# A change to a kernel

A Trainium2 kernel in raw Bass. Each change is traced through the code before it is run; then its result is given, and at the end why.

## The inputs

From the reference program:

~~~python
kernel_name = 'mk_flamingo_gated_d2_seqx_r4_f47b0b'
~~~

The reference program's inputs, by name, type and shape:

~~~text
x: float32 [8, 256, 256]
ctx_1024: float32 [8, 77, 256]
g_xattn: float32 [2]
g_ffn: float32 [2]
L0_xattn_Wq: float32 [256, 256]
L0_xattn_Wk: float32 [256, 256]
L0_xattn_Wv: float32 [256, 256]
L0_xattn_Wo: float32 [256, 256]
L0_ffn_wg: float32 [256, 8]
L0_ffn_w1: float32 [8, 256, 1024]
L0_ffn_b1: float32 [8, 1024]
L0_ffn_w2: float32 [8, 1024, 256]
L0_ffn_b2: float32 [8, 256]
L1_xattn_Wq: float32 [256, 256]
L1_xattn_bq: float32 [256]
L1_xattn_Wk: float32 [256, 256]
L1_xattn_bk: float32 [256]
L1_xattn_Wv: float32 [256, 256]
L1_xattn_bv: float32 [256]
L1_xattn_Wo: float32 [256, 256]
L1_xattn_bo: float32 [256]
L1_ffn_clip_x: float32 [1]
L1_ffn_clip_down: float32 [1]
L1_ffn_w_gate: float32 [704, 256]
L1_ffn_w_up: float32 [704, 256]
L1_ffn_w_down: float32 [256, 704]
~~~

## The kernel

This version passes the check below. Parts that the changes do not touch are left out, as marked.

~~~python
from contextlib import ExitStack
import numpy as np
import concourse.bass as bass
from concourse import mybir
F32 = mybir.dt.float32
BF16 = mybir.dt.bfloat16
U32 = mybir.dt.uint32
ALU = mybir.AluOpType
ACT = mybir.ActivationFunctionType
AX_X = mybir.AxisListType.X
ABSMAX = bass.bass_isa.ReduceOp.absmax
P = 128
B, TQ, D = 8, 256, 256
TC = 77
H, DH = 16, 16
DK = D // P
NT = B * TQ // P
E, F = 8, 1024
FK = F // P
CAP = B * TQ // E
SLOTS = E * CAP
I = 704
IK = (I + P - 1) // P
# ... lines 24 to 27 left out
QMAX = 127.0
# ... lines 29 to 35 stand in the diff
        self.parity = off % 2
        self.static = isinstance(i, int)
        self.n = 2 * i + off if self.static else i * 2 + off
    def shift(self, k):
        return Round(self.i, self.off + k, self.count)
    @property
    def valid(self):
        return not self.static or 0 <= self.n < self.count
    @property
    def half(self):
        return self.i + self.off // 2
class Stage:
    def __init__(self, sem, per):
        self.sem, self.per = sem, per
    def at(self, r, step=None):
        return r.n * self.per + (self.per if step is None else step)
def rounds(eng, body, count, first, last, lo, hi):
    for n in range(first, 2 * lo):
        body(Round(0, n, count))
    with eng.Fori(lo, hi) as i:
        body(Round(i, 0, count))
        body(Round(i, 1, count))
    for n in range(2 * hi, last + 1):
        body(Round(0, n, count))
def build(nc, a, out):
    with ExitStack() as ctx:
        def sb(name, shape, dt=F32):
            return ctx.enter_context(nc.sbuf_tensor(name, shape, dt))
        def sem(name):
            return ctx.enter_context(nc.semaphore(name))
        def stage(name, per):
            return Stage(sem(name), per)
        def carve(base, shapes):
            at, out = 0, []
            for shape in shapes:
                size = int(np.prod(shape))
                axes = "abcd"[:len(shape)]
                v = base[:, at:at + size]
                if len(shape) > 1:
                    v = v.rearrange(f"p ({' '.join(axes)}) -> p {' '.join(axes)}", **dict(zip(axes, shape)))
                out.append(v)
                at += size
# ... lines 78 to 87 stand in the diff
            (NT, D),
# ... lines 89 to 99 left out
        w0, = carve(w0b, [(4, DK, D)])
# ... lines 101 to 105 left out
        ctxT = sb("ctxT", [P, DK, B * TC])
        ctxb = sb("ctxb", [P, 2, DK, TC])
        wg = sb("wg", [P, DK, E])
        ident = sb("ident", [P, P])
# ... lines 110 to 113 left out
        headmask = sb("headmask", [P, P // DH])
        iota8 = sb("iota8", [P, E])
        iotaT = sb("iotaT", [P, TQ])
        mhalf = sb("mhalf", [P, 2])
        epsc = sb("epsc", [P, 2])
# ... lines 119 to 121 left out
        gates4 = sb("gates4", [P, 4])
# ... lines 123 to 133 left out
        st = sb("st", [P, 2, 6])
        mv = sb("mv", [P, 2, 2])
        vare = sb("vare", [P, 2])
        nmean = sb("nmean", [P, 2])
        nmr = sb("nmr", [P, 2])
        rstd = sb("rstd", [P, 2])
        st2 = sb("st2", [P, 2, 6])
        mv2 = sb("mv2", [P, 2, 2])
        vare2 = sb("vare2", [P, 2])
        nmean2 = sb("nmean2", [P, 2])
        nmr2 = sb("nmr2", [P, 2])
# ... lines 145 to 151 stand in the diff
        topi = sb("topi", [P, 2, 8], U32)
        eidx = sb("eidx", [P, 2, 2])
        ntop = sb("ntop", [P, 2])
        mask = sb("mask", [P, 2, 2, E], BF16)
# ... lines 156 to 168 stand in the diff
        b2 = sb("b2", [P, 2, D])
        dsp = sb("dsp", [P, 2, CAP // P, D])
        dspT = sb("dspT", [P, 2, DK, CAP])
# ... lines 172 to 196 left out
        wqs = (wq0[:], as_wq(ctxT[:].rearrange("p k s -> p (k s)")), as_wq(xn2[:].rearrange("p u t d -> p (u t d)")))
# ... lines 198 to 203 stand in the diff
            "x0", "x1", "w0", "w1a", "ctxT", "small", "b1", "bias", "dft", "idft", "corrm", "wdft", "wnat0", "wnat1", "wnat2")}
# ... lines 205 to 209 left out
        scat = [[sem(f"scattered_{u}{t}") for t in range(2)] for u in range(2)]
        stored = [sem(f"expert_rows_stored_{u}") for u in range(2)]
        gath = [sem(f"gathered_{t % 2}{t // 2}") for t in range(NT)]
        outs = sem("out_stored")
        passed = sem("waits_passed")
# ... lines 215 to 231 stand in the diff
        x2s, ln3, rs3, ap3, x2b = stage("x2", 2), stage("ln3_statistics", 4), stage("ln3_rstd", 4), stage("ln3", 2), stage("x2_bias", 1)
        pXH, eXH, pQF, pr = stage("xn_spectrum", 1), stage("xn_spectrum_copied", 1), stage("q_spectrum", 1), stage("spectra_products", 4)
        pCO, tk, tx, pWT, eWT, pWF, eWF = (stage("correlation", 1), stage("delays", 16), stage("delays_exp", 1), stage("delays_transposed", 1),
# ... lines 235 to 237 left out
        ln4, rs4, ap4, mx4 = stage("ln4_statistics", 4), stage("ln4_rstd", 4), stage("ln4", 2), stage("ln4_max", 1)
# ... lines 239 to 253 left out
        def alone(eng):
            eng.sem_inc(passed, 1)
        def load_gu(eng, m):
            eng.dma_start(wnat[:, 0:IK - 1, :], a["wgu"][m, 0:P * (IK - 1), :].rearrange("(m p) d -> p m d", p=P)).then_inc(ld[f"wnat{m}"], 16)
            eng.dma_start(wnat[0:TAIL, IK - 1, :], a["wgu"][m, P * (IK - 1):I, :]).then_inc(ld[f"wnat{m}"], 16)
        @block.sync
        def _(sp):
            xv = a["x"].rearrange("(t p) d -> p t d", p=P)
# ... lines 262 to 267 stand in the diff
            sp.dma_start(b1[:], a["b1"]).then_inc(ld["b1"], 16)
            for e in range(2):
                sp.dma_start(w1[:, e], a["w1"][e]).then_inc(ldw1[e], 16)
                sp.dma_start(w2[:, e], a["w2"][e]).then_inc(ldw2[e], 16)
                sp.dma_start(b2[:, e], a["b2"][e].partition_broadcast(P)).then_inc(ldb2[e], 16)
            sp.wait_ge(wtail, 1)
            load_gu(sp, 0)
            sp.dma_start(w1a[:], a["w1a"]).then_inc(ld["w1a"], 16)
            sp.dma_start(dft[:], a["dft"]).then_inc(ld["dft"], 16)
# ... lines 277 to 309 left out
        def _(gp):
            c = 0
            def const(ins):
                nonlocal c
                c += 1
                ins.then_inc(consts.sem, 1)
# ... lines 316 to 320 left out
            const(gp.memset(zeroc[:], 0.0))
            const(gp.memset(magicc[:], MAGIC))
# ... lines 323 to 335 stand in the diff
            gp.wait_ge(consts.sem, c)
            const(gp.affine_select(out=headmask[:], in_=headmask[:], compare_op=ALU.is_ge, fill=0.0, base=DH - 1, pattern=[[DH, P // DH]], channel_multiplier=-1))
# ... lines 338 to 348 stand in the diff
                gp.tensor_tensor(v[:], m[:, :, 1], epsc[:], ALU.add).then_inc(rs.sem, 1)
                gp.wait_ge(rs.sem, rs.at(r, 2))
                if r.shift(-1).valid:
                    gp.wait_ge(ap.sem, ap.at(r.shift(-1)))
                gp.tensor_tensor(o[:], v[:], mhalf[:], ALU.pow).then_inc(rs.sem, 1)
                gp.wait_ge(rs.sem, rs.at(r, 3))
# ... lines 355 to 368 stand in the diff
                for t in range(2):
# ... lines 370 to 398 stand in the diff
            gp.wait_ge(wp, 5)
# ... lines 400 to 405 stand in the diff
                for t in range(lo, hi):
                    gp.indirect_dma_start(out=yg[:, t, :], out_offset=None, in_=yexp,
                                          in_offset=bass.IndirectOffsetOnAxis(ap=slotg[:, t:t + 1], axis=0)).then_inc(gath[t], 16)
# ... lines 409 to 450 left out
        def _(pe):
            ring = (ps[:, 4], ps[:, 5])
            def mm(o, l, r, k, n):
                return pe.matmul(o, l, r, start=(k == 0), stop=(k == n - 1))
            def k0():
                pe.wait_ge(ld["ctxT"], 16)
                pe.wait_ge(ld["w0"], 16)
                for c in range(DK):
                    for n in range(2):
                        cols = slice(n * B * TC // 2, (n + 1) * B * TC // 2)
# ... lines 461 to 487 stand in the diff
                pe.wait_ge(kb.sem, kb.at(r))
# ... lines 489 to 491 left out
                for h0, h1 in ((0, 6), (6, 8), (8, 12), (12, 16)):
                    c, n = h0 // 8, h0 // SH
                    ins = pe.matmul(ps[:, n, (h0 - n * SH) * TC:(h1 - n * SH) * TC], qT[:, r.parity, c, t * P:(t + 1) * P],
                                    kbd[:, r.parity, c, h0 - 8 * c:h1 - 8 * c, :].rearrange("p h k -> p (h k)"), start=True, stop=True)
                ins.then_inc(pS.sem, 1)
# ... lines 497 to 520 stand in the diff
                turn(2)
# ... lines 522 to 537 stand in the diff
                    ins = pe.transpose(ps[:, 7, k * P:(k + 1) * P], ao[:, t, k * P:(k + 1) * P], ident[:])
                ins.then_inc(pOT.sem, 1)
            def project(r, t):
                pe.wait_ge(eOT.sem, eOT.at(r, t + 1))
                if t and r.shift(-1).valid:
                    pe.wait_ge(sl.sem, sl.at(r.shift(-1), 1))
                if not t and r.shift(-1).valid:
                    pe.wait_ge(gx.sem, gx.at(r.shift(-1)))
                if t and not r.shift(-1).valid:
                    pe.wait_ge(x1s.sem, x1s.at(r, 1))
                for k in range(DK):
# ... lines 549 to 555 stand in the diff
                    elif r.shift(1).valid:
                        pe.wait_ge(eOT.sem, eOT.at(r.shift(1), 1))
                    for k in range(DK):
                        ins = pe.transpose(ps[:, 7, k * P:(k + 1) * P], xn2[:, r.parity, t, k * P:(k + 1) * P], ident[:])
                    ins.then_inc(pX2.sem, 1)
# ... lines 561 to 565 left out
            def positions(r):
# ... lines 567 to 577 left out
            def body(r):
# ... lines 579 to 597 left out
                if p.valid:
# ... lines 599 to 605 stand in the diff
            pe.wait_ge(ld["dft"], 16)
            def kv_time(r):
                pe.wait_ge(cb2.sem, cb2.at(r))
# ... lines 609 to 667 left out
            def turn_gu(m, first):
                pe.wait_ge(wp, 5 * (m + 1))
                for k in range(DK):
                    dst = ps[:, 4 + k, 0:IK * P // 2].bitcast(BF16)
# ... lines 672 to 682 left out
            for g in range(2):
                pe.wait_ge(ewp, 3 + g)
                dst = ps[:, 4 + g, 0:3 * D // 2].bitcast(BF16).rearrange("p (m d) -> p m d", m=3)
# ... lines 686 to 762 left out
            def turn_x(r):
# ... lines 764 to 766 left out
                dst = ps[:, r.parity, 0:TQ].bitcast(BF16).rearrange("p (k s) -> p k s", k=DK)
# ... lines 768 to 801 left out
        def _(act):
            act.wait_ge(ld["small"], 48)
            act.activation(gates4[:], gates4[:], ACT.Tanh).then_inc(tan.sem, 1)
            act.activation(clips[:], clips[:], ACT.Exp, scale=-1.0).then_inc(tan.sem, 1)
            for n in range(4):
                act.wait_ge(pk0.sem, n + 1)
# ... lines 808 to 814 stand in the diff
                if r.shift(-1).valid:
                    act.wait_ge(pWO.sem, pWO.at(r.shift(-1), t + 1))
                act.copy(aoT[:, t].rearrange("p k s -> p (k s)"), ps[:, 7, 0:2 * P]).then_inc(eOT.sem, 1)
# ... lines 818 to 839 stand in the diff
                for t in range(2):
                    act.wait_ge(pX2.sem, pX2.at(r, t + 1))
# ... lines 842 to 852 stand in the diff
                    copy_out(p, 1)
                if b.valid:
                    copy_probs(b, 0)
# ... lines 856 to 861 stand in the diff
                    copy_router(p)
                if b.valid:
                    copy_probs(b, 1)
                if p.valid:
# ... lines 866 to 872 stand in the diff
                for m in range(2):
                    act.copy(KVF[:, r.n, m, :], ps[:, 2 + m, :]).then_inc(eKF.sem, 1)
            rounds(act, copy_kf, B, 0, B - 1, 1, B // 2)
            def gelu(r):
                if r.shift(-2).valid:
                    act.wait_ge(pG2.sem, pG2.at(r.shift(-2)))
                for f in range(FK):
                    act.wait_ge(pG1.sem, pG1.at(r, f // 2 + 1))
                    act.activation(hid[:, r.parity, f], ps[:, 2 + f // 2, (f % 2) * CAP:(f % 2 + 1) * CAP], ACT.Gelu_apprx_tanh,
                                   bias=b1[:, bass.ds(r.n * FK + f, 1)]).then_inc(gl.sem, 1)
# ... lines 883 to 896 left out
            for g in range(2):
                act.wait_ge(pwp, 5 + g)
                src = ps[:, 4 + g, 0:3 * D // 2].bitcast(BF16)
                if g == 0:
                    act.copy(wdT[:, 0:3].rearrange("p m d -> p (m d)"), src).then_inc(ewp, 1)
                else:
                    act.copy(wdT[:, 3:5].rearrange("p m d -> p (m d)"), src[:, 0:2 * D]).then_inc(ewp, 1)
                    act.copy(wdT[0:TAIL, 5], src[0:TAIL, 2 * D:3 * D]).then_inc(ewp, 1)
            act.wait_ge(pwp, 7)
            act.copy(dscale[:], ps[:, 2, 0:D]).then_inc(ewp, 1)
            def copy_xh(r):
                act.wait_ge(pXH.sem, pXH.at(r))
# ... lines 909 to 918 stand in the diff
                        act.wait_ge(pXH.sem, pXH.at(r.shift(-2)))
                    normalise_with(r, rs3, ap3, rstd, nmr, lambda t: xn[:, r.parity, t])
# ... lines 921 to 967 left out
            def quant_h(r):
# ... lines 969 to 974 left out
                if q.valid:
# ... lines 976 to 978 left out
                    act.activation(hq[:, q.parity, 0:HA], hr[:, q.parity, 0:HA], ACT.Identity, bias=nmagic[:]).then_inc(hqa.sem, 1)
# ... lines 980 to 1005 stand in the diff
                s = ps[:, 0:whole, 0:SH * TC].rearrange("p n (h k) -> p n h k", h=SH)
                s4 = ps[:, whole, 0:n * TC].rearrange("p (h k) -> p h k", h=n)
                dv.tensor_reduce(mx[:, t, 0:whole * SH].rearrange("p (n h) -> p n h", h=SH), s, AX_X, ALU.max)
# ... lines 1009 to 1019 stand in the diff
                v = ps[:, 6, 0:H * (DH + 1)].rearrange("p (h d) -> p h d", h=H)
                dv.reciprocal(rden[:, t], v[:, :, DH]).then_inc(nv.sem, 1)
# ... lines 1022 to 1024 left out
                dv.tensor_tensor(ao[:, t].rearrange("p (h d) -> p h d", h=H), v[:, :, 0:DH],
                                 rden[:, t][:, :, None].broadcast_to([P, H, DH]), ALU.mult).then_inc(nv.sem, 1)
            def residual1(r, t):
                dv.wait_ge(pWO.sem, pWO.at(r, t + 1))
# ... lines 1029 to 1040 stand in the diff
                lg = ps[:, 3, 0:2 * E].rearrange("p (t e) -> p t e", t=2)
                for t in range(2):
                    dv.max(top[:, t], lg[:, t]).then_inc(ga.sem, 1)
                dv.wait_ge(ga.sem, ga.at(r, 2))
# ... lines 1045 to 1062 left out
            def place(r):
                n = 0
                def step(ins):
                    nonlocal n
                    n += 1
                    ins.then_inc(sl.sem, 1)
                    dv.wait_ge(sl.sem, sl.at(r, n))
                dv.wait_ge(pLOC.sem, pLOC.at(r))
                dv.wait_ge(gx.sem, gx.at(r))
# ... lines 1072 to 1089 stand in the diff
                if b.valid:
# ... lines 1091 to 1106 left out
            dv.memset(wnat[TAIL:P, IK - 1, :], 1.0).then_inc(wtail, 1)
# ... lines 1108 to 1118 stand in the diff
            dv.wait_ge(ld["bias"], 64)
            def bias_kv(r):
                dv.wait_ge(pKV.sem, pKV.at(r))
# ... lines 1122 to 1125 left out
            def quantise(m, v, o):
                nr = v.shape[1]
# ... lines 1128 to 1144 left out
            def expert(r):
# ... lines 1146 to 1153 left out
                if q.valid:
                    dv.wait_ge(pG2.sem, pG2.at(q))
                    dv.wait_ge(ldb2[q.parity], 16 * (q.half + 1))
                    if q.shift(-2).valid:
                        dv.wait_ge(stored[q.parity], 16 * q.half)
# ... lines 1159 to 1180 stand in the diff
                    dv.wait_ge(pr.sem, pr.at(r.shift(-1)))
                q = ps[:, 6 + r.parity, :].rearrange("p (m d) -> p m d", m=2)
                dv.tensor_tensor(prod[:, 0:2], q, KVF[:, r.n, :, 0:D], ALU.mult).then_inc(pr.sem, 1)
                dv.tensor_tensor(prod[:, 2], q[:, 1], KVF[:, r.n, 0, 0:D], ALU.mult).then_inc(pr.sem, 1)
# ... lines 1185 to 1205 left out
            def step(ins):
                nonlocal n
                n += 1
                ins.then_inc(tk.sem, 1)
                dv.wait_ge(tk.sem, n)
# ... lines 1211 to 1240 left out
            def residual3(r):
                dv.wait_ge(pY.sem, pY.at(r))
                dv.wait_ge(x2b.sem, x2b.at(r))
                xv = x[:, bass.ds(r.n * 2, 2), :]
# ... lines 1245 to 1253 stand in the diff
                                 apply_absolute_value=True).then_inc(mx4.sem, 1)
# ... lines 1255 to 1398 left out
~~~

## The check

Each version is built for the chip and then run in the instruction-level simulator with its race detector on. The run must end, and the outputs must be finite and agree with the reference within bounds. A version can fail by a data race, a semaphore race, a deadlock, NaN or inf, wrong values, a read of memory that it has not written, or a refusal by the build. The simulator fills memory that was never written with NaN and refuses most reads of bytes that still belong to an earlier tile.

## Change 1, to the kernel above

~~~diff
--- before.py
+++ after.py
@@ -29,7 +29,12 @@
 MAGIC = 1.5 * 2.0 ** 23
 HA = 2
 SH = 6
-HG = 4
+TCP = 80
+HB, KB = 8, 16
+KC = TCP // KB
+NC = (H // HB) * KC
+GROUPS = ((0, 4), (4, 8), (8, NC))
+NG = len(GROUPS)
 class Round:
     def __init__(self, i, off, count):
         self.i, self.off, self.count = i, off, count
@@ -78,10 +83,12 @@
             assert at <= base.shape[1], (at, base.shape)
             return out
         pool = sb("pool", [P, 9 * 2048])
-        (kbd, prob, probT, k0T, xnT, qT, ao, aoT, x2T, zeros) = carve(pool, [
+        (kbd, prob, probT, k0T, xnT, qT, ao, aoT, x2T, zeros, vblk, vpk) = carve(pool, [
             (2, DK, P // DH, TC),
-            (2, H, TC), (2, H, P), (DK, B * TC), (DK, TQ), (2, DK, TQ), (2, D), (2, DK, P), (2, DK, P), (1024,)])
-        probT = probT[0:TC]
+            (2, H, TCP), (2, NC, P), (DK, B * TC), (DK, TQ), (2, DK, TQ), (2, D), (2, DK, P), (2, DK, P), (1024,),
+            (2, NC, HB, DH + 1),
+            (KC, B, 2, DH)])
+        v0s, = carve(vblk[0:TC].rearrange("p u c h d -> p (u c h d)"), [(HB, B, 2, DH)])
         (hid, yex, KVF, yg, wdTw) = carve(pool, [
             (2, FK, CAP), (2, CAP // P, D),
             (B, 2, 2 * D),
@@ -145,7 +152,6 @@
         rstd2 = sb("rstd2", [P, 2])
         xn = sb("xn", [P, 2, 2, D])
         xn2 = sb("xn2", [P, 2, 2, D])
-        v0 = sb("v0", [TC, 2, H, DH + 1])
         mx = sb("mx", [P, 2, H])
         rden = sb("rden", [P, 2, H])
         top = sb("top", [P, 2, 8])
@@ -156,13 +162,13 @@
         seen = sb("seen", [P, 2, E], BF16)
         seen1 = sb("seen1", [P, E])
         gexp = sb("gexp", [P, 2, E])
-        gsum = sb("gsum", [P, 2])
+        gsum = sb("gsum", [P, NT])
         lm = sb("lm", [P, 2, E])
         pos = sb("pos", [P, 2])
-        slot = sb("slot", [P, 2])
-        keep = sb("keep", [P, 2])
+        slot = sb("slot", [P, NT])
+        keep = sb("keep", [P, NT])
         skip = sb("skip", [P, 2])
-        grec = sb("grec", [P, 2])
+        grec = sb("grec", [P, NT])
         slots = sb("slots", [P, 2, 2], U32)
         slotg = sb("slotg", [P, NT], U32)
         gk = sb("gk", [P, NT])
@@ -198,6 +204,7 @@
         wqd = wqs[2].rearrange("p m d -> p (m d)")[:, 0:2 * I].rearrange("p (h i) -> p h i", h=2)
         wnd = wnat[:].rearrange("p m d -> p (m d)")[:, 0:2 * I].rearrange("p (h i) -> p h i", h=2)
         ps = ctx.enter_context(nc.psum_tensor("ps", [P, 8, 512], F32))
+        vdram = nc.dram_tensor("values_by_head", [HB, TCP, B * 2 * DH], F32, kind="Internal").ap()
         disp = nc.dram_tensor("dispatched", [SLOTS, D], F32, kind="Internal").ap()
         yexp = nc.dram_tensor("expert_rows", [SLOTS, D], F32, kind="Internal").ap()
         ld = {n: sem("loaded_" + n) for n in (
@@ -215,17 +222,20 @@
         wtail = sem("weights_tail_set")
         consts = stage("consts_ready", 1)
         tan = stage("gates_tanh", 1)
-        ln1, rs1 = stage("ln1", 6), stage("ln1_rstd", 2)
-        cb, kb = stage("ctx_batch_copied", 1), stage("keys_block_diagonal", 1)
+        ln1, rs1, ap1 = stage("ln1_statistics", 4), stage("ln1_rstd", 4), stage("ln1", 2)
+        kb, vb = stage("keys_block_diagonal", 1), stage("values_block_diagonal", 1)
+        pV, eV = sem("values_product"), sem("values_copied")
+        vpad, vst, vld, vones = sem("values_padded"), sem("values_stored"), sem("values_loaded"), sem("value_ones")
         pk0, ek0 = stage("k0T_product", 1), stage("k0T_copied", 1)
-        pA, eA = stage("xT_v_q_product", 3), stage("xT_v_q_copied", 3)
+        pA, eA = stage("xT_q_product", 2), stage("xT_q_copied", 2)
         pS, ms, ex = stage("scores", 2), stage("scores_less_max", 4), stage("probabilities", 2)
-        pPT, ePT, pAV = stage("prob_transposed", 8), stage("probT_copied", 8), stage("attended", 2)
+        pPT, ePT, pAV = stage("prob_transposed", 2 * NG), stage("probT_copied", 2 * NG), stage("attended", 2)
         nv = stage("attended_normalised", 4)
         pOT, eOT, pWO, x1s = stage("ao_transposed", 2), stage("aoT_copied", 2), stage("ao_projected", 2), stage("x1", 2)
-        ln2, rs2 = stage("ln2", 6), stage("ln2_rstd", 2)
+        ln2, rs2, ap2 = stage("ln2_statistics", 4), stage("ln2_rstd", 4), stage("ln2", 2)
         pX2, eX2, pLG = stage("x2_transposed", 2), stage("x2T_copied", 2), stage("router_logits", 1)
-        ga, gx, pLOC, sl = stage("chosen", 9), stage("gate_exp", 2), stage("positions", 1), stage("slots_known", 11)
+        ga, gx, pLOC, sl = stage("chosen", 9), stage("gate_exp", 2), stage("positions", 1), stage("slots_known", 6)
+        bulk = sem("gates_and_slots")
         pD, eD = stage("dsp_transposed", 1), stage("dspT_copied", 1)
         pG1, gl, pG2, ye = stage("hidden_product", 4), stage("hidden_gelu", 8), stage("expert_product", 1), stage("expert_rows", 1)
         cb2, pKV, eKV, pKF, eKF = stage("ctx_batch2", 1), stage("kv_product", 1), stage("kv_biased", 1), stage("kv_spectrum", 1), stage("kv_spectrum_copied", 2)
@@ -262,6 +272,11 @@
             sp.dma_start(x[:, 0:4, :], xv[:, 0:4, :]).then_inc(ld["x0"], 16)
             sp.dma_start(ctxT[:], a["ctxT"]).then_inc(ld["ctxT"], 16)
             sp.dma_start(w0[:], a["w0"]).then_inc(ld["w0"], 16)
+            sp.wait_ge(eV, B)
+            sp.dma_start(vdram[:, 0:TC, :].rearrange("h k n -> k h n"), v0s.rearrange("k h b g d -> k h (b g d)")).then_inc(vst, 16)
+            sp.wait_ge(vpad, 16)
+            sp.wait_ge(vst, 16)
+            sp.dma_start(vpk.rearrange("p c b g d -> p c (b g d)"), vdram.rearrange("h (k c) n -> (h k) c n", c=KC)).then_inc(vld, 16)
             sp.dma_start(x[:, 4:NT, :], xv[:, 4:NT, :]).then_inc(ld["x1"], 16)
             for dst, src in ((wg[:], a["wg"]), (gates4[:], a["gates"].partition_broadcast(P)), (clips[:], a["clips"].partition_broadcast(P))):
                 sp.dma_start(dst, src).then_inc(ld["small"], 16)
@@ -323,13 +338,14 @@
             const(gp.memset(nmagic[:], -MAGIC))
             const(gp.memset(onesf[:], 1.0))
             const(gp.memset(onesb[:], 1.0))
-            const(gp.memset(v0[:], 1.0))
+            const(gp.memset(prob, 0.0))
             const(gp.memset(seen[:], 0.0))
             const(gp.iota(iota8[:], [[1, E]], base=0, channel_multiplier=0, allow_small_or_imprecise_dtypes=True))
             const(gp.iota(iotaT[:], [[1, TQ]], base=0, channel_multiplier=0, allow_small_or_imprecise_dtypes=True))
             gp.wait_ge(consts.sem, c)
             for e in range(SLOTS * D // (P * 1024)):
                 gp.dma_start(disp.rearrange("(e p t) d -> e p (t d)", p=P, t=4)[e], zeros[:]).then_inc(zeroed, 16)
+            gp.dma_start(vdram[:, TC:TCP, :], zeros[0:HB, 0:(TCP - TC) * B * 2 * DH].rearrange("h (k n) -> h k n", k=TCP - TC)).then_inc(vpad, 16)
             const(gp.affine_select(out=ident[:], in_=ident[:], compare_op=ALU.not_equal, fill=1.0, base=0, pattern=[[-1, P]], channel_multiplier=1))
             const(gp.affine_select(out=trib[:], in_=onesb[:], compare_op=ALU.is_ge, fill=0.0, base=0, pattern=[[1, P]], channel_multiplier=-1))
             const(gp.affine_select(out=headmask[:], in_=headmask[:], compare_op=ALU.is_ge, fill=0.0, base=0, pattern=[[-DH, P // DH]], channel_multiplier=1))
@@ -338,11 +354,6 @@
             const(gp.tensor_copy(identb[:], ident[:]))
             assert c == CONSTS
             gp.wait_ge(consts.sem, c)
-            def rstd_of(r, ln, rs, step, m, v, o):
-                gp.wait_ge(ln.sem, ln.at(r, step))
-                gp.tensor_tensor(v[:], m[:, :, 1], epsc[:], ALU.add).then_inc(rs.sem, 1)
-                gp.wait_ge(rs.sem, rs.at(r, 1))
-                gp.tensor_tensor(o[:], v[:], mhalf[:], ALU.pow).then_inc(rs.sem, 1)
             def scales_of(r, ln, rs, ap, m, v, o, nm, nr):
                 gp.wait_ge(ln.sem, ln.at(r, 4))
                 gp.tensor_tensor(nm[:], zeroc[:], m[:, :, 0], ALU.subtract).then_inc(rs.sem, 1)
@@ -355,14 +366,19 @@
                 gp.tensor_tensor(nr[:], nm[:], o[:], ALU.mult).then_inc(rs.sem, 1)
             def keys(r):
                 if r.shift(-2).valid:
-                    gp.wait_ge(pA.sem, pA.at(r.shift(-2), 2))
-                gp.tensor_copy(ctxb[:, r.parity], ctxT[:, :, bass.ds(r.n * TC, TC)]).then_inc(cb.sem, 1)
-                if r.shift(-2).valid:
                     gp.wait_ge(pS.sem, pS.at(r.shift(-2)))
                 for k in range(DK):
                     ins = gp.tensor_tensor(kbd[:, r.parity, k], k0T[:, k, None, bass.ds(r.n * TC, TC)].broadcast_to([P, P // DH, TC]),
                                            headmask[:, :, None].broadcast_to([P, P // DH, TC]), ALU.mult)
                 ins.then_inc(kb.sem, 1)
+            def values(r):
+                if r.shift(-2).valid:
+                    gp.wait_ge(pAV.sem, pAV.at(r.shift(-2)))
+                for g in range(2):
+                    ins = gp.tensor_tensor(vblk[:, r.parity, g * KC:(g + 1) * KC, :, 0:DH],
+                                           vpk[:, :, r.n, g, None, :].broadcast_to([P, KC, HB, DH]),
+                                           headmask[:, None, :, None].broadcast_to([P, KC, HB, DH]), ALU.mult)
+                ins.then_inc(vb.sem, 1)
             def scatter(r):
                 gp.wait_ge(sl.sem, sl.at(r))
                 alone(gp)
@@ -370,29 +386,37 @@
                     gp.indirect_dma_start(out=disp, out_offset=bass.IndirectOffsetOnAxis(ap=slots[:, r.parity, t:t + 1], axis=0),
                                           in_=xn2[:, r.parity, t, :], in_offset=None, bounds_check=SLOTS - 1,
                                           oob_is_err=False).then_inc(scat[r.parity][t], 16)
-            gp.wait_ge(ld["ctxT"], 16)
             gp.wait_ge(ek0.sem, 4)
-            rstd_of(Round(0, 0, B), ln1, rs1, 4, mv, vare, rstd)
+            scales_of(Round(0, 0, B), ln1, rs1, ap1, mv, vare, rstd, nmean, nmr)
             keys(Round(0, 0, B))
-            rstd_of(Round(0, 1, B), ln1, rs1, 4, mv, vare, rstd)
+            scales_of(Round(0, 1, B), ln1, rs1, ap1, mv, vare, rstd, nmean, nmr)
+            gp.wait_ge(vld, 16)
+            for u in range(2):
+                ins = gp.tensor_copy(vblk[:, u, :, :, DH], headmask[:, None, :].broadcast_to([P, NC, HB]))
+            ins.then_inc(vones, 1)
+            gp.wait_ge(vones, 1)
+            values(Round(0, 0, B))
+            def ctx2(r):
+                if r.shift(-2).valid:
+                    gp.wait_ge(pKV.sem, pKV.at(r.shift(-2)))
+                gp.tensor_copy(ctxb[:, r.parity], ctxT[:, :, bass.ds(r.n * TC, TC)]).then_inc(cb2.sem, 1)
+            ctx2(Round(0, 0, B))
+            ctx2(Round(0, 1, B))
             gp.wait_ge(zeroed, 16 * (SLOTS * D // (P * 1024)))
             def body(r):
                 if r.shift(1).valid:
                     keys(r.shift(1))
-                if r.shift(-1).valid:
-                    rstd_of(r.shift(-1), ln2, rs2, 4, mv2, vare2, rstd2)
+                    values(r.shift(1))
+                if r.shift(-1).valid:
+                    scales_of(r.shift(-1), ln2, rs2, ap2, mv2, vare2, rstd2, nmean2, nmr2)
                 if r.shift(2).valid:
-                    rstd_of(r.shift(2), ln1, rs1, 4, mv, vare, rstd)
+                    scales_of(r.shift(2), ln1, rs1, ap1, mv, vare, rstd, nmean, nmr)
                 if r.shift(-1).valid:
                     scatter(r.shift(-1))
             rounds(gp, body, B, 0, B, 1, 3)
-            def ctx2(r):
-                if r.shift(-2).valid:
-                    gp.wait_ge(pKV.sem, pKV.at(r.shift(-2)))
-                else:
-                    gp.wait_ge(pA.sem, pA.at(Round(0, B - 1, B), 2))
-                gp.tensor_copy(ctxb[:, r.parity], ctxT[:, :, bass.ds(r.n * TC, TC)]).then_inc(cb2.sem, 1)
-            rounds(gp, ctx2, B, 0, B - 1, 1, B // 2)
+            with gp.Fori(1, B // 2) as i:
+                ctx2(Round(i, 0, B))
+                ctx2(Round(i, 1, B))
             gp.wait_ge(tan.sem, 2)
             gp.wait_ge(ld["bias"], 64)
             gp.tensor_scalar(bo[:], bo[:], gates4[:, 1:2], None, ALU.mult).then_inc(bosc, 1)
@@ -400,6 +424,7 @@
             load_gu(gp, 1)
             gp.wait_ge(wp, 10)
             gp.dma_start(wnd, a["wd"].rearrange("(h p) i -> p h i", p=P)).then_inc(ld["wnat2"], 16)
+            gp.wait_ge(bulk, 5)
             for u in range(2):
                 gp.wait_ge(stored[u], 16 * (E // 2))
             def gather(lo, hi):
@@ -461,27 +486,27 @@
                         for k in range(DK):
                             ins = mm(ps[:, 2 * c + n, 0:B * TC // 2], w0[:, 1, k, c * P:(c + 1) * P], ctxT[:, k, cols], k, DK)
                         ins.then_inc(pk0.sem, 1)
+            def v0():
+                for b in range(B):
+                    for k in range(DK):
+                        ins = mm(ps[0:TC, 4 + b // 2, (b % 2) * D:(b % 2 + 1) * D], ctxT[:, k, b * TC:(b + 1) * TC], w0[:, 2, k], k, DK)
+                    if b % 2:
+                        ins.then_inc(pV, 1)
             def proj(r):
-                pe.wait_ge(ln1.sem, ln1.at(r))
+                pe.wait_ge(ap1.sem, ap1.at(r))
                 prev = r.shift(-1)
                 if prev.valid:
-                    pe.wait_ge(ePT.sem, ePT.at(prev, 3))
+                    pe.wait_ge(ePT.sem, ePT.at(prev, 2))
                 for t in range(2):
                     for k in range(DK):
-                        ins = pe.transpose(ring[0][:, k * TQ + t * P:k * TQ + (t + 1) * P], xn[:, r.parity, t, k * P:(k + 1) * P], ident[:])
-                ins.then_inc(pA.sem, 1)
-                pe.wait_ge(cb.sem, cb.at(r))
-                if r.shift(-2).valid:
-                    pe.wait_ge(eOT.sem, eOT.at(r.shift(-2), 2))
-                for k in range(DK):
-                    ins = mm(ps[0:TC, 7, 0:D], ctxb[:, r.parity, k], w0[:, 2, k], k, DK)
+                        ins = pe.transpose(ring[1][:, k * TQ + t * P:k * TQ + (t + 1) * P], xn[:, r.parity, t, k * P:(k + 1) * P], ident[:])
                 ins.then_inc(pA.sem, 1)
                 pe.wait_ge(eA.sem, eA.at(r, 1))
                 if prev.valid:
-                    pe.wait_ge(ePT.sem, ePT.at(prev, 4))
+                    pe.wait_ge(ePT.sem, ePT.at(prev, 3))
                 for c in range(DK):
                     for k in range(DK):
-                        ins = mm(ring[1][:, c * TQ:(c + 1) * TQ], w0[:, 0, k, c * P:(c + 1) * P], xnT[:, k], k, DK)
+                        ins = mm(ring[0][:, c * TQ:(c + 1) * TQ], w0[:, 0, k, c * P:(c + 1) * P], xnT[:, k], k, DK)
                 ins.then_inc(pA.sem, 1)
             def scores(r, t):
                 pe.wait_ge(eA.sem, eA.at(r))
@@ -497,24 +522,27 @@
             def attend(r, t):
                 pe.wait_ge(ex.sem, ex.at(r, t + 1))
                 def turn(g):
-                    if g >= 2:
-                        pe.wait_ge(ePT.sem, ePT.at(r, 4 * t + g - 1))
-                    elif t:
-                        if r.shift(1).valid:
-                            pe.wait_ge(eA.sem, eA.at(r.shift(1), 1 + 2 * g))
-                        else:
-                            pe.wait_ge(ePT.sem, ePT.at(r, 3 + g))
-                    elif r.shift(-1).valid:
-                        pe.wait_ge(ePT.sem, ePT.at(r.shift(-1), 7 + g))
+                    n = r.shift(1)
+                    if g == 2:
+                        pe.wait_ge(ePT.sem, ePT.at(r, NG * t + 1))
+                    elif not t and r.shift(-1).valid:
+                        pe.wait_ge(ePT.sem, ePT.at(r.shift(-1), NG + 2 + g))
+                    elif not t:
+                        pe.wait_ge(eA.sem, eA.at(r))
+                    elif n.valid:
+                        pe.wait_ge(eA.sem, eA.at(n, 1 + g))
                     else:
-                        pe.wait_ge(eA.sem, eA.at(r))
-                    for h in range(HG):
-                        ins = pe.transpose(ring[g % 2][0:TC, h * P:(h + 1) * P], prob[:, t, g * HG + h], ident[:])
+                        pe.wait_ge(ePT.sem, ePT.at(r, 2 + g))
+                    blocks = [prob[:, t, h:h + HB].rearrange("p h k -> p (h k)") for h in range(0, H, HB)]
+                    for c in range(*GROUPS[g]):
+                        o = c - GROUPS[g][0]
+                        ins = pe.transpose(ring[(g + t) % 2][:, o * P:(o + 1) * P], blocks[c // KC][:, c % KC::KC], ident[:])
                     ins.then_inc(pPT.sem, 1)
                 def values(g):
-                    pe.wait_ge(ePT.sem, ePT.at(r, 4 * t + g + 1))
-                    for h in range(g * HG, (g + 1) * HG):
-                        ins = pe.matmul(ps[:, 6, h * (DH + 1):(h + 1) * (DH + 1)], probT[:, t, h], v0[:, r.parity, h], start=True, stop=True)
+                    pe.wait_ge(ePT.sem, ePT.at(r, NG * t + g + 1))
+                    for c in range(*GROUPS[g]):
+                        n = HB * (DH + 1)
+                        ins = mm(ps[:, 6, c // KC * n:(c // KC + 1) * n], probT[:, t, c], vblk[:, r.parity, c].rearrange("p h d -> p (h d)"), c % KC, KC)
                     return ins
                 turn(0)
                 turn(1)
@@ -522,16 +550,12 @@
                 p = r if t else r.shift(-1)
                 if p.valid:
                     pe.wait_ge(nv.sem, nv.at(p, 2 if t else 4))
-                pe.wait_ge(eA.sem, eA.at(r, 2))
+                pe.wait_ge(vb.sem, vb.at(r))
                 values(0)
-                turn(3)
                 values(1)
-                values(2)
-                values(3).then_inc(pAV.sem, 1)
+                values(2).then_inc(pAV.sem, 1)
             def turn_out(r, t):
                 pe.wait_ge(nv.sem, nv.at(r, 2 * t + 2))
-                if t == 0 and r.shift(1).valid:
-                    pe.wait_ge(eA.sem, eA.at(r.shift(1), 2))
                 if t == 1 and r.shift(-1).valid:
                     pe.wait_ge(eX2.sem, eX2.at(r.shift(-1), 2))
                 for k in range(DK):
@@ -549,7 +573,7 @@
                     ins = mm(ps[:, 3, 0:D], aoT[:, t, k], w0[:, 3, k], k, DK)
                 ins.then_inc(pWO.sem, 1)
             def router(r):
-                pe.wait_ge(ln2.sem, ln2.at(r))
+                pe.wait_ge(ap2.sem, ap2.at(r))
                 for t in range(2):
                     if t == 1:
                         pe.wait_ge(eX2.sem, eX2.at(r, 1))
@@ -599,7 +623,9 @@
                     positions(p)
             pe.wait_ge(consts.sem, CONSTS)
             k0()
+            v0()
             pe.wait_ge(ek0.sem, 4)
+            pe.wait_ge(eV, B)
             pe.wait_ge(ld["small"], 48)
             rounds(pe, body, B, -1, B, 1, 3)
             pe.wait_ge(ld["w1a"], 16)
@@ -808,7 +834,7 @@
                 act.copy(k0T[:, n // 2, (n % 2) * B * TC // 2:(n % 2 + 1) * B * TC // 2], ps[:, n, 0:B * TC // 2]).then_inc(ek0.sem, 1)
             def probs(r, t):
                 act.wait_ge(ms.sem, ms.at(r, 2 * t + 2))
-                v = prob[:, t].rearrange("p h k -> p (h k)")
+                v = prob[:, t, :, 0:TC]
                 act.activation(v, v, ACT.Exp).then_inc(ex.sem, 1)
             def copy_out(r, t):
                 act.wait_ge(pOT.sem, pOT.at(r, t + 1))
@@ -818,22 +844,32 @@
             def copy_probs(r, t):
                 if r.shift(-1).valid:
                     act.wait_ge(pAV.sem, pAV.at(r.shift(-1), t + 1))
-                for g in range(4):
-                    act.wait_ge(pPT.sem, pPT.at(r, 4 * t + g + 1))
-                    act.copy(probT[:, t, g * HG:(g + 1) * HG].rearrange("k h s -> k (h s)"), ps[0:TC, 4 + g % 2, :]).then_inc(ePT.sem, 1)
+                for g, (lo, hi) in enumerate(GROUPS):
+                    act.wait_ge(pPT.sem, pPT.at(r, NG * t + g + 1))
+                    act.copy(probT[:, t, lo:hi].rearrange("p c s -> p (c s)"), ps[:, 4 + (g + t) % 2, 0:(hi - lo) * P]).then_inc(ePT.sem, 1)
             def copy_proj(r):
                 act.wait_ge(pA.sem, pA.at(r, 1))
                 if r.shift(-1).valid:
-                    act.wait_ge(pA.sem, pA.at(r.shift(-1), 3))
-                act.copy(xnT[:].rearrange("p k s -> p (k s)"), ps[:, 4, :]).then_inc(eA.sem, 1)
+                    act.wait_ge(pA.sem, pA.at(r.shift(-1), 2))
+                act.copy(xnT[:].rearrange("p k s -> p (k s)"), ps[:, 5, :]).then_inc(eA.sem, 1)
                 act.wait_ge(pA.sem, pA.at(r, 2))
                 if r.shift(-2).valid:
-                    act.wait_ge(pAV.sem, pAV.at(r.shift(-2)))
-                act.copy(v0[:, r.parity, :, 0:DH], ps[0:TC, 7, 0:D].rearrange("k (h d) -> k h d", h=H)).then_inc(eA.sem, 1)
-                act.wait_ge(pA.sem, pA.at(r, 3))
-                if r.shift(-2).valid:
                     act.wait_ge(pS.sem, pS.at(r.shift(-2)))
-                act.mul(qT[:, r.parity].rearrange("p k s -> p (k s)"), ps[:, 5, :], DH ** -0.5).then_inc(eA.sem, 1)
+                act.mul(qT[:, r.parity].rearrange("p k s -> p (k s)"), ps[:, 4, :], DH ** -0.5).then_inc(eA.sem, 1)
+            def normalise_with(r, rs, ap, rr, nr, dst):
+                act.wait_ge(rs.sem, rs.at(r))
+                for t in range(2):
+                    act.activation(dst(t), x[:, r.n * 2 + t, :], ACT.Identity, bias=nr[:, t:t + 1], scale=rr[:, t:t + 1]).then_inc(ap.sem, 1)
+            def norm1(r):
+                if r.shift(-2).valid:
+                    act.wait_ge(pA.sem, pA.at(r.shift(-2), 1))
+                normalise_with(r, rs1, ap1, rstd, nmr, lambda t: xn[:, r.parity, t])
+            def norm2(r):
+                if r.shift(-2).valid:
+                    for t in range(2):
+                        act.wait_ge(scat[r.parity][t], 16 * r.half)
+                    act.wait_ge(pX2.sem, pX2.at(r.shift(-2)))
+                normalise_with(r, rs2, ap2, rstd2, nmr2, lambda t: xn2[:, r.parity, t])
             def copy_router(r):
                 if r.shift(-1).valid:
                     act.wait_ge(pLG.sem, pLG.at(r.shift(-1)))
@@ -842,11 +878,9 @@
                     act.copy(x2T[:, t].rearrange("p k s -> p (k s)"), ps[:, 7, 0:2 * P]).then_inc(eX2.sem, 1)
             def gate(r):
                 act.wait_ge(ga.sem, ga.at(r, 5))
-                if r.shift(-1).valid:
-                    act.wait_ge(sl.sem, sl.at(r.shift(-1)))
                 for t in range(2):
                     act.activation(gexp[:, t], ps[:, 3, t * E:(t + 1) * E], ACT.Exp, bias=ntop[:, t:t + 1],
-                                   accum_out=gsum[:, t:t + 1]).then_inc(gx.sem, 1)
+                                   accum_out=gsum[:, bass.ds(r.n * 2 + t, 1)]).then_inc(gx.sem, 1)
             def body(r):
                 b, p, n = r, r.shift(-1), r.shift(1)
                 if p.valid:
@@ -856,6 +890,8 @@
                     probs(b, 1)
                 if n.valid:
                     copy_proj(n)
+                if p.valid:
+                    norm2(p)
                 if b.valid:
                     copy_out(b, 0)
                 if p.valid:
@@ -866,7 +902,10 @@
                     gate(p)
                 if n.valid:
                     probs(n, 0)
+                if r.shift(2).valid:
+                    norm1(r.shift(2))
             act.wait_ge(consts.sem, CONSTS)
+            norm1(Round(0, 0, B))
             rounds(act, body, B, -1, B, 1, 3)
             def copy_kf(r):
                 act.wait_ge(pKF.sem, pKF.at(r))
@@ -909,10 +948,6 @@
                 if r.shift(-2).valid:
                     act.wait_ge(pQF.sem, pQF.at(r.shift(-2)))
                 act.copy(xh[:, r.parity].rearrange("p k s -> p (k s)"), ps[:, r.parity, :]).then_inc(eXH.sem, 1)
-            def normalise_with(r, rs, ap, rr, nr, dst):
-                act.wait_ge(rs.sem, rs.at(r))
-                for t in range(2):
-                    act.activation(dst(t), x[:, r.n * 2 + t, :], ACT.Identity, bias=nr[:, t:t + 1], scale=rr[:, t:t + 1]).then_inc(ap.sem, 1)
             def spectra(r):
                 if r.valid:
                     if r.shift(-2).valid:
@@ -980,26 +1015,20 @@
             rounds(act, quant_h, B, 0, B, 2, B // 2)
         @block.vector
         def _(dv):
-            def layer_norm(r, ln, rs, s, m, rr, src, dst, free=None):
+            def statistics(r, ln, rs, s, m):
+                if r.shift(-1).valid:
+                    dv.wait_ge(rs.sem, rs.at(r.shift(-1)))
                 alone(dv)
                 for t in range(2):
-                    dv.bn_stats(s[:, t], src(t)).then_inc(ln.sem, 1)
+                    dv.bn_stats(s[:, t], tile_of(r, t)).then_inc(ln.sem, 1)
                 dv.wait_ge(ln.sem, ln.at(r, 2))
                 alone(dv)
                 for t in range(2):
                     dv.bn_aggr(m[:, t], s[:, t]).then_inc(ln.sem, 1)
-                if free:
-                    free()
-                dv.wait_ge(rs.sem, rs.at(r))
-                for t in range(2):
-                    dv.tensor_scalar(dst(t), src(t), m[:, t, 0:1], rr[:, t:t + 1], ALU.subtract, ALU.mult).then_inc(ln.sem, 1)
             def tile_of(r, t):
                 return x[:, r.n * 2 + t, :]
             def norm1(r):
-                def free():
-                    if r.shift(-2).valid:
-                        dv.wait_ge(pA.sem, pA.at(r.shift(-2), 1))
-                layer_norm(r, ln1, rs1, st, mv, rstd, lambda t: tile_of(r, t), lambda t: xn[:, r.parity, t], free)
+                statistics(r, ln1, rs1, st, mv)
             def less_max(r, t):
                 dv.wait_ge(pS.sem, pS.at(r, t + 1))
                 whole, n = H // SH, H % SH
@@ -1009,11 +1038,11 @@
                 dv.tensor_reduce(mx[:, t, whole * SH:H], s4, AX_X, ALU.max).then_inc(ms.sem, 1)
                 dv.wait_ge(ms.sem, ms.at(r, 2 * t + 1))
                 if r.shift(-1).valid:
-                    dv.wait_ge(pPT.sem, pPT.at(r.shift(-1), 4 * t + 4))
-                dv.tensor_tensor(prob[:, t, 0:whole * SH].rearrange("p (n h) k -> p n h k", h=SH), s,
+                    dv.wait_ge(pPT.sem, pPT.at(r.shift(-1), NG * (t + 1)))
+                dv.tensor_tensor(prob[:, t, 0:whole * SH, 0:TC].rearrange("p (n h) k -> p n h k", h=SH), s,
                                  mx[:, t, 0:whole * SH].rearrange("p (n h) -> p n h", h=SH)[:, :, :, None].broadcast_to([P, whole, SH, TC]),
                                  ALU.subtract)
-                dv.tensor_tensor(prob[:, t, whole * SH:H], s4, mx[:, t, whole * SH:H][:, :, None].broadcast_to([P, n, TC]),
+                dv.tensor_tensor(prob[:, t, whole * SH:H, 0:TC], s4, mx[:, t, whole * SH:H][:, :, None].broadcast_to([P, n, TC]),
                                  ALU.subtract).then_inc(ms.sem, 1)
             def normalise(r, t):
                 dv.wait_ge(pAV.sem, pAV.at(r, t + 1))
@@ -1029,12 +1058,7 @@
                 dv.scalar_tensor_tensor(tile_of(r, t), ps[:, 3, 0:D], gates4[:, 0:1], tile_of(r, t), ALU.mult, ALU.add).then_inc(x1s.sem, 1)
             def norm2(r):
                 dv.wait_ge(x1s.sem, x1s.at(r))
-                def free():
-                    if r.shift(-2).valid:
-                        for t in range(2):
-                            dv.wait_ge(scat[r.parity][t], 16 * r.half)
-                        dv.wait_ge(pX2.sem, pX2.at(r.shift(-2)))
-                layer_norm(r, ln2, rs2, st2, mv2, rstd2, lambda t: tile_of(r, t), lambda t: xn2[:, r.parity, t], free)
+                statistics(r, ln2, rs2, st2, mv2)
             def choose(r):
                 dv.wait_ge(pLG.sem, pLG.at(r))
                 alone(dv)
@@ -1072,18 +1096,14 @@
                 lo = ps[:, 3, 0:2 * E].rearrange("p (t e) -> p t e", t=2)
                 step(dv.tensor_tensor(lm[:], lo, mask[:, r.parity], ALU.mult))
                 step(dv.tensor_reduce(pos[:], lm[:], AX_X, ALU.add))
-                step(dv.scalar_tensor_tensor(slot[:], eidx[:, r.parity], float(CAP), pos[:], ALU.mult, ALU.add))
-                step(dv.tensor_scalar(keep[:], pos[:], float(CAP), None, ALU.is_le))
-                step(dv.tensor_scalar(skip[:], keep[:], -2.0 * SLOTS, 2.0 * SLOTS - 1, ALU.mult, ALU.add))
+                at = bass.ds(r.n * 2, 2)
+                step(dv.scalar_tensor_tensor(slot[:, at], eidx[:, r.parity], float(CAP), pos[:], ALU.mult, ALU.add))
+                step(dv.tensor_scalar(keep[:, at], pos[:], float(CAP), None, ALU.is_le))
+                step(dv.tensor_scalar(skip[:], keep[:, at], -2.0 * SLOTS, 2.0 * SLOTS - 1, ALU.mult, ALU.add))
                 if r.shift(-2).valid:
                     for t in range(2):
                         dv.wait_ge(scat[r.parity][t], 16 * r.half)
-                step(dv.tensor_tensor(slots[:, r.parity], slot[:], skip[:], ALU.add))
-                step(dv.tensor_scalar(slot[:], slot[:], -1.0, float(SLOTS - 1), ALU.add, ALU.min))
-                step(dv.tensor_copy(slotg[:, bass.ds(r.n * 2, 2)], slot[:]))
-                step(dv.reciprocal(grec[:], gsum[:]))
-                step(dv.tensor_scalar(grec[:], grec[:], gates4[:, 2:3], None, ALU.mult))
-                step(dv.tensor_tensor(gk[:, bass.ds(r.n * 2, 2)], grec[:], keep[:], ALU.mult))
+                step(dv.tensor_tensor(slots[:, r.parity], slot[:, at], skip[:], ALU.add))
                 assert n == sl.per
             def body(r):
                 b, p, n = r, r.shift(-1), r.shift(1)
@@ -1108,11 +1128,21 @@
             dv.wait_ge(ld["x0"], 16)
             norm1(Round(0, 0, B))
             norm1(Round(0, 1, B))
+            for b in range(B):
+                dv.wait_ge(pV, b // 2 + 1)
+                dv.tensor_copy(v0s[:, :, b], ps[0:TC, 4 + b // 2, (b % 2) * D:(b % 2 + 1) * D].rearrange("k (g h d) -> k h g d", g=2, h=HB)).then_inc(eV, 1)
             dv.wait_ge(tan.sem, 2)
             dv.wait_ge(consts.sem, CONSTS)
             dv.wait_ge(ld["x1"], 16)
             less_max(Round(0, 0, B), 0)
             rounds(dv, body, B, 0, B, 1, 3)
+            dv.tensor_scalar(slot[:], slot[:], -1.0, float(SLOTS - 1), ALU.add, ALU.min).then_inc(bulk, 1)
+            dv.reciprocal(grec[:], gsum[:]).then_inc(bulk, 1)
+            dv.wait_ge(bulk, 2)
+            dv.tensor_copy(slotg[:], slot[:]).then_inc(bulk, 1)
+            dv.tensor_scalar(grec[:], grec[:], gates4[:, 2:3], None, ALU.mult).then_inc(bulk, 1)
+            dv.wait_ge(bulk, 4)
+            dv.tensor_tensor(gk[:], grec[:], keep[:], ALU.mult).then_inc(bulk, 1)
             dv.tensor_scalar(clips[:], clips[:], QMAX, QMAX, ALU.mult, ALU.add).then_inc(sch, 1)
             dv.wait_ge(sch, 1)
             dv.reciprocal(clipr[:], clips[:]).then_inc(sch, 1)
@@ -1159,22 +1189,12 @@
                     dv.tensor_tensor(yex[:, q.parity], ps[:, 6 + q.parity, :].rearrange("p (t d) -> p t d", t=2),
                                      b2[:, q.parity][:, None, :].broadcast_to([P, 2, D]), ALU.add).then_inc(ye.sem, 1)
             rounds(dv, expert, E, 0, E + 1, 2, 4)
-            def statistics(r, ln, s, m):
-                alone(dv)
-                for t in range(2):
-                    dv.bn_stats(s[:, t], tile_of(r, t)).then_inc(ln.sem, 1)
-                dv.wait_ge(ln.sem, ln.at(r, 2))
-                alone(dv)
-                for t in range(2):
-                    dv.bn_aggr(m[:, t], s[:, t]).then_inc(ln.sem, 1)
             def residual2(r):
                 for t in range(2):
                     dv.scalar_tensor_tensor(tile_of(r, t), yg[:, r.n * 2 + t, :], gk[:, bass.ds(r.n * 2 + t, 1)], tile_of(r, t),
                                             ALU.mult, ALU.add).then_inc(x2s.sem, 1)
                 dv.wait_ge(x2s.sem, x2s.at(r))
-                if r.shift(-1).valid:
-                    dv.wait_ge(rs3.sem, rs3.at(r.shift(-1)))
-                statistics(r, ln3, st, mv)
+                statistics(r, ln3, rs3, st, mv)
             def products(r):
                 dv.wait_ge(pQF.sem, pQF.at(r))
                 if r.shift(-1).valid:
@@ -1245,9 +1265,7 @@
                 dv.scalar_tensor_tensor(xv, ps[:, 4 + r.parity, :].rearrange("p (t d) -> p t d", t=2), gates4[:, 1:2], xv,
                                         ALU.mult, ALU.add).then_inc(x3s.sem, 1)
                 dv.wait_ge(x3s.sem, x3s.at(r))
-                if r.shift(-1).valid:
-                    dv.wait_ge(rs4.sem, rs4.at(r.shift(-1)))
-                statistics(r, ln4, st2, mv2)
+                statistics(r, ln4, rs4, st2, mv2)
             def largest(r):
                 dv.wait_ge(ap4.sem, ap4.at(r))
                 dv.tensor_reduce(amax[:, bass.ds(r.n * 2, 2)], yg[:, bass.ds(r.n * 2, 2), :], AX_X, ALU.max,
~~~

### Trace

**Step 1. Inventory, in the diff's order.**
- Constants: `HG` goes; `TCP=80`, `HB=8`, `KB=16`, `KC=5`, `NC=10`, `GROUPS`, `NG=3` arrive.
- Pool: `prob` is padded to 80 keys, `probT` becomes (2,10,128), `vblk` and `vpk` are added, and `v0s` lies over `vblk`.
- `v0` goes; `gsum`, `slot`, `keep`, `grec` widen to `NT`.
- `vdram` is added.
- Semaphores: `ln1`/`rs1`/`ap1` and `ln2`/`rs2`/`ap2` become 4/4/2 per round; `cb` goes; `vb`, `pV`, `eV`, `vpad`, `vst`, `vld`, `vones`, `bulk` are added; `pA`/`eA` are 2, `pPT`/`ePT` 6, `sl` 6.
- SP: a wait on `eV`, the `vdram` store, waits, and the `vpk` load go in after the `w0` load.
- GP: `prob` memset, `vpad` DMA, `scales_of` for LN1/LN2, `values`, `ctx2` moved, a `bulk` wait.
- PE: `v0()` into banks 4–7; `proj`, `attend`, `turn_out`, `router` reworked.
- ACT: `copy_probs`, `copy_proj`, `norm1`, `norm2`, `gate`.
- DVE: `statistics` gains a wait on `rs` of the previous round; `place` is shortened; `v0s` copies and the bulk gate arithmetic are added.

**Step 2. Space in the pool.** Words: 2464+2560+2560+1232+512+1024+512+512+512+1024+2720+1280 = 16912, against 18432. `v0s` needs 8·8·2·16 = 2048 of the 2720 in `vblk`. Both fit.

**Step 3. Do the packed keys and values agree?** `vdram.rearrange("h (k c) n -> (h k) c n", c=KC)` puts head h, key 5·kb+c on partition 16h+kb. The transpose takes `blocks[c // KC][:, c % KC::KC]`, whose column j is flat index 5j+c, so with j=16h+kb it is head h, key 5·kb+c. `headmask` is one where partition // 16 equals the head. The two layouts match. The heads split as g·8+h in `"k (g h d) -> k h g d"`, and block c//5 lands at columns 136·g of bank 6, which is what `normalise` reads as 16×17.

**Step 4. Padding.** Keys 77–79 of `prob` come from `const(gp.memset(prob, 0.0))`, and the later writes touch only `0:TC`. That memset takes the place of the `v0` memset, so the count against `CONSTS` is unchanged. Rows 77–79 of `vdram` come from `zeros[0:HB, 0:768]`, and SP waits on `vpad` 16 before the load. The padded columns are defined.

**Step 5. Accumulation in bank 6.** Group 1 covers c = 4..7: c=4 ends the first chain, and c=5 starts the second with `start`. That start clears the bits of the bank, but the first chain is already finished, and the PSUM page of the Trainium skill says the bits are cleared, not the data. The chains never interleave.

**Step 6. Can the startup proceed on all queues?** The new SP wait sits early:
`sp.wait_ge(eV, B)` comes after the loads of `x0`, `ctxT`, `w0`, and before the loop whose three DMAs do `.then_inc(ld["small"], 16)`. So `ld["small"]` stays 0 until `eV` reaches 8.

Who raises `eV`? Only DVE: `for b in range(B): dv.wait_ge(pV, b // 2 + 1)` and the `tensor_copy` with `.then_inc(eV, 1)`. This loop follows `norm1(Round(0, 0, B))` and `norm1(Round(0, 1, B))`.

**Step 7. Does DVE get past the two norm1 calls?** Round 0: `r.shift(-1)` has n = −1, static and not valid, so there is no wait; `bn_stats` and `bn_aggr` take `ln1` to 4. Round 1: `r.shift(-1)` has n = 0, valid, so the new line `dv.wait_ge(rs.sem, rs.at(r.shift(-1)))` waits for `rs1` ≥ 0·4+4 = 4. The old `layer_norm` also waited on `rs1`, so a DVE wait on GP here is not new; what it now stands in front of is the `eV` loop.

**Step 8. Who raises `rs1` to 4?** GP, in `scales_of(Round(0, 0, B), ln1, rs1, ap1, mv, vare, rstd, nmean, nmr)`, four increments. The line just before it is `gp.wait_ge(ek0.sem, 4)`. So GP issues none of them until `ek0` is 4.

**Step 9. Who raises `ek0`?** ACT, in the loop `for n in range(4): act.wait_ge(pk0.sem, n + 1)` with `act.copy(k0T...)...then_inc(ek0.sem, 1)`. The ACT block opens with `act.wait_ge(ld["small"], 48)`, then the Tanh and Exp on `gates4` and `clips`, then that loop. ACT therefore issues no copy until `ld["small"]` is 48.

The ring is closed: ACT needs `small` 48 from SP; SP needs `eV` 8 from DVE; DVE needs `rs1` 4 from GP; GP needs `ek0` 4 from ACT.

**Step 10. Is there an escape?** Could another queue raise `small`? The value 48 is exactly the three SP DMAs, and they stand in SP's program after the wait. Could `ek0` move otherwise? The one printed increment is ACT's. Could PE help? `k0()` needs only `ctxT` and `w0`, and `v0()` raises `pV` to 4 with no further wait printed, so PE is ready, then stalls at `pe.wait_ge(ek0.sem, 4)`. Before the change SP had no wait ahead of the small loads, so ACT was released. The ring depends on no timing: each edge is an in-order wait on its own queue.

**Step 11. Remaining places, briefly.** `vblk` ones: `gp.wait_ge(vld, 16)` follows the store's `vst`, so `v0s` is read out before `vblk` is overwritten. `scales_of` writes `nmean` after `ln1` of that round, which DVE raises only after `rs1` of the previous round, so the reuse is ordered. `values` on GP uses three free dims, the same rank that `less_max` gives its `tensor_tensor`. `place` has six steps against `sl` = 6, and `bulk` reaches 5 for the gather. None of these is reached first, and no build refusal shows.

**Step 12. Forecast.** The four-queue ring of steps 6–9 is certain on every schedule and met in the first rounds, before any attention work. Nothing earlier in the startup would produce a bad value or a race. The run is expected to stop with SP on `eV`, DVE on `rs1`, GP on `ek0` and ACT on `loaded_small`.

Verdict before the run: it deadlocks (chance of passing: 3 in 100).

### Result

The version deadlocked.

~~~text
DeadlockException: Deadlock detected!
simulate(): machine quiescent with 11 timeline(s) still parked — deadlock:
  Core 0: ACT waits for SP, SP waits for DVE, DVE waits for PL, PL waits for ACT.
  The program has branches, so an instruction said to be still to come may never run.
  Core 0: ACT is stuck at I-2617 (Activation, kernel.py:830): loaded_small (Sem105) is 0 and must be >= 48. SP I-61 (DMACopy, kernel.py:282) would add 16, but comes 4 instructions after I-56, where SP is stuck; 2 more instructions would add to it.
  Core 0: SP is stuck at I-56 (DMACopy, kernel.py:276): values_copied (Sem157) is 0 and must be >= 8. DVE I-3745 (TensorCopy, kernel.py:1133) would add 1, but comes 6 instructions after I-3737, where DVE is stuck; 7 more instructions would add to it.
  Core 0: DVE is stuck at I-3737 (EventSemaphore, just before kernel.py:1023): ln1_rstd (Sem152) is 0 and must be >= 4. PL I-243 (TensorTensor, kernel.py:359) would add 1, but comes 1 instruction after I-242, where PL is stu
~~~

## Trying a fix

Steps 6 to 9 found this ring. The message confirms each edge: ACT has `loaded_small` 0 of 48, SP `values_copied` 0 of 8, DVE `ln1_rstd` 0 of 4. The cut-off PL line fits `gp.wait_ge(ek0.sem, 4)`. Issuing the three small loads before SP's new wait releases ACT.

~~~diff
--- before.py
+++ after.py
@@ -273,4 +273,6 @@
             sp.dma_start(ctxT[:], a["ctxT"]).then_inc(ld["ctxT"], 16)
             sp.dma_start(w0[:], a["w0"]).then_inc(ld["w0"], 16)
+            for dst, src in ((wg[:], a["wg"]), (gates4[:], a["gates"].partition_broadcast(P)), (clips[:], a["clips"].partition_broadcast(P))):
+                sp.dma_start(dst, src).then_inc(ld["small"], 16)
             sp.wait_ge(eV, B)
             sp.dma_start(vdram[:, 0:TC, :].rearrange("h k n -> k h n"), v0s.rearrange("k h b g d -> k h (b g d)")).then_inc(vst, 16)
@@ -279,6 +281,4 @@
             sp.dma_start(vpk.rearrange("p c b g d -> p c (b g d)"), vdram.rearrange("h (k c) n -> (h k) c n", c=KC)).then_inc(vld, 16)
             sp.dma_start(x[:, 4:NT, :], xv[:, 4:NT, :]).then_inc(ld["x1"], 16)
-            for dst, src in ((wg[:], a["wg"]), (gates4[:], a["gates"].partition_broadcast(P)), (clips[:], a["clips"].partition_broadcast(P))):
-                sp.dma_start(dst, src).then_inc(ld["small"], 16)
             sp.dma_start(b1[:], a["b1"]).then_inc(ld["b1"], 16)
             for e in range(2):
~~~

The small loads need no on-chip result, so ACT reaches 48 and raises `ek0` to 4; GP then raises `rs1`, DVE raises `eV` to 8, and SP resumes. The total of 48 and every space stay the same. `x1` may remain late, since DVE waits for it only after its `eV` loop. The main risk is a second fault in the reworked attention rounds, which the startup ring kept from running; their printed bank turns and waits recount correctly. Chance of passing: 77 in 100.

The patched version passed the check.

The pass confirms the ring as the fault and bears out the forecast: no second fault showed in the attention rounds. The patched version was not run on a chip. The patch cures the fault, adds no wait and gives up no part of the change. The loads of `x1`, `b1` and the weights other than `w0` and `wg` still stand behind the `eV` wait; no printed line makes `eV` depend on them.

## Why change 1 failed

The rule comes from the code and the message: a queue does not reach an increment that stands behind its own unmet wait. The old kernel had the DVE, GP and ACT waits too, but SP's small loads followed no wait, so ACT was always released.

A chip would hang too: these are real semaphore waits, and the Trainium skill's "Debugging Trainium Hangs" lists an unsatisfiable set of waits as a cause of a hang.

The trace in hindsight. Steps 6 to 9 decided it, and they hold. Step 10 correctly ruled out another source for `small`. The pool total recounts to 16912 words against 18432, and `place` to six steps. Step 11 rests partly on left-out lines; the patched version leaves its points unchanged and passed, so the simulator raises no objection to them there.

To carry over. When a wait is inserted into a queue, list every increment that now stands behind it and follow each waiter through the other queues back to the new wait.
